# A change to a kernel

A Trainium2 kernel in raw Bass. Each change is traced through the code before it is run; then its result is given, and at the end why.

## The inputs

From the reference program:

~~~python
kernel_name = 'mk_gnn_preln_d4_gnn_r32_426ea2'
~~~

The reference program's inputs, by name, type and shape:

~~~text
x: float32 [3125, 128]
src: int32 [50000]
dst: int32 [50000]
edge_attr_64: float32 [50000, 64]
L0_gnn_W: float32 [128, 128]
L0_gnn_b: float32 [128]
L0_gnn_gamma: float32 [128]
L0_gnn_beta: float32 [128]
L1_gnn_Wq: float32 [128, 128]
L1_gnn_bq: float32 [128]
L1_gnn_Wk: float32 [128, 128]
L1_gnn_bk: float32 [128]
L1_gnn_Wv: float32 [128, 128]
L1_gnn_bv: float32 [128]
L1_gnn_We: float32 [64, 128]
L1_gnn_Wskip: float32 [128, 128]
L1_gnn_bskip: float32 [128]
L1_gnn_g1: float32 [128]
L1_gnn_b1: float32 [128]
L1_gnn_g2: float32 [128]
L1_gnn_b2: float32 [128]
L1_gnn_Wf1: float32 [128, 512]
L1_gnn_bf1: float32 [512]
L1_gnn_Wf2: float32 [512, 128]
L1_gnn_bf2: float32 [128]
L2_gnn_fc1_w: float32 [384, 128]
L2_gnn_attn_l1: float32 [3, 128]
L2_gnn_attn_r1: float32 [3, 128]
L2_gnn_res1_w: float32 [384, 128]
L2_gnn_bias1: float32 [3, 128]
L2_gnn_fc2_w: float32 [128, 384]
L2_gnn_attn_l2: float32 [1, 128]
L2_gnn_attn_r2: float32 [1, 128]
L2_gnn_res2_w: float32 [128, 384]
L2_gnn_bias2: float32 [1, 128]
L3_gnn_Wl0: float32 [128, 128]
L3_gnn_Wr0: float32 [128, 128]
L3_gnn_b0: float32 [128]
L3_gnn_g0: float32 [128]
L3_gnn_be0: float32 [128]
L3_gnn_rm0: float32 [128]
L3_gnn_rv0: float32 [128]
L3_gnn_Wl1: float32 [128, 128]
L3_gnn_Wr1: float32 [128, 128]
L3_gnn_b1: float32 [128]
L3_gnn_g1: float32 [128]
L3_gnn_be1: float32 [128]
L3_gnn_rm1: float32 [128]
L3_gnn_rv1: float32 [128]
~~~

## The kernel

This version passes the check below. Parts that the changes do not touch are left out, as marked.

~~~python
from contextlib import ExitStack
import concourse.bass as bass
import numpy as np
from concourse import mybir
F32 = mybir.dt.float32
BF16 = mybir.dt.bfloat16
I32 = mybir.dt.int32
ALU = mybir.AluOpType
ACT = mybir.ActivationFunctionType
AX_X = mybir.AxisListType.X
P = 128
N, E, D, ED = 3125, 50000, 128, 64
# ... lines 13 to 18 left out
GC = 4
NG = -(-E // (P * GC))
CH = NG * GC
# ... lines 22 to 24 left out
H1, C1 = 8, 16
# ... lines 26 to 31 left out
WEIGHTED = {"attn": (H1, C1, 0.25), "gat1": (H2, D, 1.0), "gat2": (1, D, 1.0)}
# ... lines 33 to 50 left out
NPR = NG // 2
PB = 2 * GC
# ... lines 53 to 67 left out
def groups_by(b):
    return max(0, b - SAME0) * NG // (NB - SAME0)
# ... lines 70 to 72 left out
assert NG % 2 == 0 and CH % QA == 0 and CQ <= P
# ... lines 74 to 77 left out
        self.sem = sem
        self.base = {p: n * i for i, p in enumerate(passes)}
    def at(self, p, i, back=0):
        return self.base[p] + i - back + 1
class RingSignal:
    def __init__(self, sems, passes, dmas=1, n=NG):
# ... lines 84 to 91 left out
    def at(self, p, g, before=0):
        return (g // self.ring + 1 - before) * self.each + self.base[p][g % self.ring]
# ... lines 94 to 99 left out
    def at(self, name, turn=0):
        return self.base + self.index[name] + turn * self.n
def ticks(stages):
    for i in range(-2, NPR + 2):
        for what, per, off in stages:
            n = per * i + off
            if 0 <= n < (NG if per == 2 else NPR):
# ... lines 107 to 109 left out
        self.sem, self.n, self.place, self.seq = sem, 0, {}, {}
# ... lines 111 to 119 left out
    def at(self, stage, name, j=NJ - 1):
        return self.place[stage, name, j]
# ... lines 122 to 125 left out
def gnn_stack_kernel(nc, out, x, src, dst, edge_attr_64, **w):
    ctx = ExitStack()
    with ctx:
# ... lines 129 to 139 left out
        same_hbm = hbm("same_hbm", [NG, P, GC * P], BF16)
        q_tab = hbm("q_tab", [NP, D])
        row_tab = {"attn": hbm("t_attn", [NP, 2 * D]), "gat1": hbm("t_gat1", [NP, D + H2]),
                   "gat2": hbm("t_gat2", [NP, D + 1])}
        adj_hbm = hbm("adj_hbm", [NC, P, KEYS * P], BF16)
        starts = {"attn": hbm("starts_q", [EP + NP, D]), "gat1": hbm("starts_er1", [EP + NP, H2]),
                  "gat2": hbm("starts_er2", [EP + NP, 2])}
        er_tab = {"gat1": hbm("er_gat1", [NP, H2]), "gat2": hbm("er_gat2", [NP, 2])}
        ends = {p: hbm(f"ends_{p}", [EP + P + CH, width(p)]) for p in PASSES}
        ident = sb("ident", [P, P])
# ... lines 150 to 159 left out
        span_m = sb("span_m", [H1, 4, CH])
        spread = sb("spread", [H1, P])
# ... lines 162 to 207 left out
        rec = sb("rec", [P, 2, NT * H1])
# ... lines 209 to 211 left out
        er_all = {"gat1": sb("er_all1", [P, NT, H2]), "gat2": sb("er_all2", [P, NT, 2])}
# ... lines 213 to 220 left out
                at += n
            return got
        arena = sb("arena", [P, 29476])
        agg, scratch = arena[:, 0:10264], arena[:, 10264:21096]
        def place(at, parts, *dims):
            n = int(np.prod(dims))
            letters = "abcd"[:len(dims)]
            return arena[0:parts, at:at + n].rearrange(f"p ({' '.join(letters)}) -> p {' '.join(letters)}",
                                                       **dict(zip(letters, dims)))
        wide_w = H2 * (D + 1)
        row_b = place(0, P, RB, GC, 2 * D)
        q_b = place(9700, P, UNROLL, GC, D)
        er_c = place(9700, P, CH, H2)
        same_f = place(11748, P, RB, GC, P)
        msg = place(15844, P, 4, GC * wide_w)
        o_b = place(22036, P, 2, GC * wide_w)
        at_b = place(25132, P, UNROLL, GC, ED)
        at_t = place(26156, ED, 2, GC * P)
        brk_b = place(27180, PB * H1, UNROLL, P + 1)
        fwd = place(27696, PB * H1, 2, P)
        mx = place(27952, PB * H1, 2, P)
        edge_m = place(28208, PB * H1, NPR, 2)
        prod = place(28306, P, GC, D)
        y_gcn = place(3200, P, NT, D)
        tab_gcn = place(10264, P, NT, 3 * D)
        ht_gcn = place(19864, P, NP)
        q_all = tab_gcn[:, :, 0:D]
        y_attn = place(3400, P, NT, D)
        yt_attn = place(6600, P, NP)
        hid = place(9800, P, FF // P, NP)
        tab_attn = place(22600, P, NT, D + H2)
        tab_gat1 = place(9700, P, NT, D + 1)
        at_gat1 = place(12925, P, H2, NP)
        neg_b = place(22525, P, 2, H2, TURN * P)
        pos_b = place(25597, P, 2, H2, TURN * P)
        first_rows = place(23384, CQ, QA, D)
        er_r = place(23896, CQ, QA, P * H2)
        goes_on = place(25432, CQ, QA, P)
        r_rows = place(9700, CQ, QA, wide_w)
        z_rows = place(11748, CQ, QA, wide_w)
        f_rows = place(13296, CQ, QA, wide_w)
        ex_sb = place(14844, P, 4, CH)
# ... lines 263 to 271 stand in the diff
        adj_v = 2 * KEYS * P // 2
        xs0 = carve(arena, {"xs": (P, (NT, XW), BF16)}, adj_v)["xs"]
        vrow_at = adj_v + NT * XW // 2
        hn = carve(arena, {"hn": (P, (NT, D), F32)}, vrow_at)["hn"]
        work_at = vrow_at + NC * DG * D
        adj = carve(arena, {"adj": (P, (2, KEYS, P), BF16)})["adj"]
        adj_end = adj[:, (NC - 1) % 2, :, :].rearrange("p k s -> p (k s)")[:, 0:KEYS * LAST]
        early_steps = carve(arena, {"es": (P, (NC, P), I32), "ed": (P, (NC, P), I32), "key_i": (P, (NC, P), I32),
                                    "lo_s": (P, (NC, P), F32)}, vrow_at)
        es, ed, key_i, lo_s = (early_steps[k] for k in ("es", "ed", "key_i", "lo_s"))
        look = carve(arena, {"cmp": (P, (NC, CH - 1), F32), "val_i": (P, (CH,), I32), "val_f": (P, (CH,), F32),
                             }, 8000)
        cmp, val_i, val_f = (look[k] for k in ("cmp", "val_i", "val_f"))
        work = carve(arena, {"iota_rep": (P, (P, BATCH), BF16), "lo_t": (P, (NC, P), BF16), "key_t": (P, (NC, P), BF16),
                             "hot_e": (P, (3, P, BATCH), BF16), "hot_k": (P, (3, KEYS, BATCH), BF16),
                             "dst_row": (P, (UNROLL, GC, P), I32)}, work_at)
        iota_rep, lo_t, key_t, hot_e, hot_k, dst_row = (
            work[k] for k in ("iota_rep", "lo_t", "key_t", "hot_e", "hot_k", "dst_row"))
        block_i = dst_row[:, 0, :, :].rearrange("p k e -> p (k e)")[:, 0:CH]
        hist_at = work_at + P * BATCH // 2 + NC * P
        hists = carve(arena, {"hot_lo": (P, (2, P, WIDE), BF16), "hot_hi": (P, (2, NT, WIDE), BF16)}, hist_at)
        hot_lo, hot_hi = hists["hot_lo"], hists["hot_hi"]
        agg_t = carve(arena, {"agg_t": (P, (NP,), F32)})["agg_t"]
        ring_at = 25 * (D + 1) + 7
        ring = carve(arena, {"ring": (P, (RING, HI * DG * P), BF16)}, ring_at)["ring"]
        late_v = ring_at + RING * HI * DG * P // 2
        late = carve(arena, {"v_parts": (P, (3, UNITS, D), BF16), "v_rows": (P, (2, DG, D), F32),
                             "xs": (P, (NT, 3, D), BF16), "sel": (P, (SEL_W,), BF16)}, late_v)
        v_parts, v_late, xs1, sel_late = (late[k] for k in ("v_parts", "v_rows", "xs", "sel"))
        part2 = carve(arena, {"part2": (P, (NT, D), F32)}, late_v)["part2"]
        v_early = carve(arena, {"v_rows": (P, (NC, DG, D), F32)}, vrow_at)["v_rows"]
        sels = carve(arena, {"sel": (P, (SEL_W,), F32), "sel_b": (P, (SPAN_AT[NC],), BF16)}, work_at)
        sel_early, sel_b = sels["sel"], sels["sel_b"]
        by_dl = place(3200, DG, NGRP, DG)
        sel_of = {"gcn": sel_early, "sage1": sel_late, "sage2": sel_late}
        xs_of = {"gcn": xs0, "sage1": xs1, "sage2": xs1}
        prep = carve(agg, {k: (CQ, (QA, P), dt) for k, dt in (("src_r", I32), ("dst_r", I32), ("prev_r", I32),
                                                              ("src_rf", F32), ("dst_rf", F32), ("brk_r", F32))}
                     | {"part_i": (P, (2, CH), I32),
                        "lo_f": (P, (CH,), BF16), "hi_f": (P, (CH,), BF16)})
        src_r, dst_r, prev_r, src_rf, dst_rf, brk_r = (prep[k] for k in ("src_r", "dst_r", "prev_r", "src_rf", "dst_rf", "brk_r"))
        part_i, lo_f, hi_f = (prep[k] for k in ("part_i", "lo_f", "hi_f"))
# ... lines 314 to 317 left out
        logit = sb("logit", [P, 2, PB * H1])
        dif = sb("dif", [P, 2, PB * H1])
# ... lines 320 to 327 left out
        def bank(b, n=1):
            return ps[:, b * BANK:(b + n) * BANK]
# ... lines 330 to 343 left out
        starts_in = RingSignal([sem(f"starts_in{i}") for i in range(4)], ("attn",))
        attr_in = RingSignal([sem(f"attr_in{i}") for i in range(4)], ("attn",))
        brk_in = RingSignal([sem(f"brk_in{i}") for i in range(4)], wp, n=NPR)
# ... lines 347 to 350 left out
        same_done = Count(sem("same_done"), ("gcn",), NG)
# ... lines 352 to 371 left out
        attr_t_done = Count(sem("attr_t_done"), ("attn",), NG)
        attr_sb_done = Count(sem("attr_sb_done"), ("attn",), NG)
        e_done = Count(sem("e_done"), ("attn",), NG)
        kve_done = Count(sem("kve_done"), ("attn",), NG)
        prod_done = Count(sem("prod_done"), wp, NG)
        logit_done = Count(sem("logit_done"), wp, NG)
        logit_t_done = Count(sem("logit_t_done"), wp, NPR)
        fwd_done = Count(sem("fwd_done"), wp, NPR)
        max_done = Count(sem("max_done"), wp, NPR)
        max_t_done = Count(sem("max_t_done"), wp, NPR)
        kept_done = Count(sem("kept_done"), wp, NPR)
        dif_done = Count(sem("dif_done"), wp, NPR)
        exp_done = Count(sem("exp_done"), wp, NPR)
        msg_done = Count(sem("msg_done"), wp, NG)
        same_f_done = Count(sem("same_f_done"), wp, NG)
        sum_done = Count(sem("sum_done"), wp, NG)
        evac_done = Count(sem("evac_done"), wp, NG)
        dst_done = Count(sem("dst_done"), ("attn",), NG)
        edge_m_ps = sem("edge_m_ps")
        span_dve, span_exp, span_set = sem("span_dve"), sem("span_exp"), sem("span_set")
# ... lines 392 to 417 left out
        pe_o.lay("gat1", ("feat", 3), ("lin", 1), ("tr", 0), apart=("feat",))
        act_o.lay("gat1", ("neg", 1), ("pos", 1), ("ex", 1), ("tc", 0))
        dve_o.lay("gat1", ("den", 0), ("rec", 0), ("num", 0), ("elu", 2), ("out", 3), apart=("out",))
        act_o.lay("gat2", ("sda", 0), ("mid", 1), ("apa", 0), ("hi", 0))
        dve_o.lay("gat2", ("den", 0), ("rec", 0), ("num", 0), ("yr", 0), ("xad", 0), ("bna", 0), ("aga", 0), ("r1", 1),
# ... lines 423 to 434 left out
        chain("prep", ["consts", "pads", "iota_f", "look_lt", "look_sum", "look_ps", "look_i",
                       "sort_pool", "sort_dve", "sort_pe", "cast",
                       "cols", "cols_i"])
        for p in ("gcn",) + PASSES + ("sage1", "sage2"):
            if p in WEIGHTED:
                chain("s_" + p, ["firsts"] if p == "attn" else ["er_in", "er_scan", "er_ps", "er_sb"])
                chain("x_" + p, ["z_in", "r_out"])
        def own_chain(name, names):
            return Steps(names, 0), sem(name)
        sort_c, s_sort = own_chain("s_sort", ["in", "hist", "pre", "pre_sb", "tot", "rank"])
        bits_c, s_bits = own_chain("s_bits", ["and", "lo", "hi", "brk", "brk2"])
        ln_c, s_ln = own_chain("s_ln", ["sum", "neg", "sq", "sd", "rs", "nm", "h"])
        out_c, s_out = own_chain("s_out", ["read", "max", "sqrt", "recip"])
        bnd_c, s_bnd = own_chain("s_bnd", ["ps", "sb", "link", "cont"])
        wt_c, s_wts = own_chain("s_wts", ["ps", "sb"])
        bn_c, s_bn = own_chain("s_bn", ["var", "sd", "rs", "a", "b1", "b2", "b3"])
        in_c, s_in = own_chain("s_in", ["ps", "by_dl", "tiny", "read", "cum_ps", "tot", "cum", "max", "scan", "ex", "last"])
        norm_c, s_norm = own_chain("s_norm", ["sqrt"])
        idx_c, s_idx = own_chain("s_idx", ["nz", "end", "end_ii", "end_xor", "end_f", "end_m", "end_i",
                                           "blk_i", "blk_f", "start", "inner", "blk_m", "blk_n", "gi_m", "gi",
                                           "st_i", "st_x", "st_f", "id_f", "st_d", "st_m", "st_n", "start_i"])
        s_apart_act, s_apart_dve, s_apart_pool, s_apart_sp, s_apart_pe = (
            sem(f"s_apart_{e}") for e in ("act", "dve", "pool", "sp", "pe"))
        def apart(eng, own):
            eng.sem_inc(own, 1)
        block = ctx.enter_context(nc.Block())
        def bc(ap, shape):
            return ap.to_broadcast(shape)
        def tiles(ap, j):
            return ap[:, TURNS[j][0]:TURNS[j][1], :]
        def count(j):
            return TURNS[j][1] - TURNS[j][0]
        def part(ap, t):
            return ap[:, t * P:(t + 1) * P]
        def split_of(j, s):
            return xs0[:, TURNS[j][0]:TURNS[j][1], s * D:(s + 1) * D]
        def split_at(order, b):
            return [(step, j) for step, j in order.seq["n0"]
                    if SPLIT_AT[step] + 3 * j // 2 == b]
        def nodes_of(ap, j):
            return ap[..., TURNS[j][0] * P:TURNS[j][1] * P]
        def units(ch):
# ... lines 477 to 482 stand in the diff
            heads, cols, _ = WEIGHTED[p]
            return 1 if p == "attn" else heads
        cols_of, at_cols = {}, 0
        for p in PASSES:
            cols_of[p] = at_cols
            at_cols += col_chunks(p) + 1
        def col_at(p, ch):
            return cols_of[p] + ch + 1
        SPAN_STEPS = 5
        span_of, at_span = {}, 0
        for p in PASSES:
            span_of[p] = at_span + SPAN_STEPS
            at_span += SPAN_STEPS + 3 * (col_chunks(p) + 1)
        def span_end(p):
            return span_of[p]
        scatters = {p: (i + 1) * 16 * NT for i, p in enumerate(PASSES)}
        firsts = {p: (i + 1) * 16 * QA for i, p in enumerate(PASSES)}
        stores = {p: 16 * 2 * NJ * (i + 1) for i, p in enumerate(PASSES)}
        def agg_at(p, j):
            return 16 * count(j) * (PASSES.index(p) + 1)
        @block.sync
        def _(sp):
            loads = [0]
            def load(dst_ap, src_ap):
                sp.dma_start(dst_ap, src_ap).then_inc(s_load, 16)
                loads[0] += 16
            def landed():
                sp.wait_ge(s_load, loads[0])
            sp.wait_ge(s_ends, 1)
            def edges(o, n):
                sp.dma_start(o, n).then_inc(s_edge_r, 16)
            by_row = lambda v, n: v.rearrange("(a t e) -> t a e", a=n, e=P)
            row_of_blocks = lambda v: v.rearrange("(t e) -> t e", e=P)
            tail = E % P
            edges(dst_r[:, 0:3, :], by_row(dst[0:3 * CQ * P], 3))
            edges(prev_r[:, 1:3, :], by_row(dst[CQ * P - 1:3 * CQ * P - 1], 2))
            edges(prev_r[1:CQ, 0, :], row_of_blocks(dst[P - 1:CQ * P - 1]))
            edges(prev_r[0:1, 0, 1:P], dst[0:P - 1].rearrange("(t e) -> t e", t=1))
            sp.wait_ge(s_edge_r, EDGE_R)
            def listed(o, i):
                sp.dma_start(o, i).then_inc(s_edges, 16)
            listed(edst[P:P + E].rearrange("(a n) -> a n", a=16), dst.rearrange("(a n) -> a n", a=16))
# ... lines 525 to 591 left out
            for g in range(NG):
                store_same(g)
                if g + UNROLL < NG:
# ... lines 595 to 597 left out
                elif g in (71, 73):
                    p = ("gat1", "gat2")[(g - 71) // 2]
# ... lines 600 to 628 left out
            def edge_pass(p):
# ... lines 630 to 649 left out
                def load_breaks(i):
                    if i >= UNROLL:
                        sp.wait_ge(max_done.sem, max_done.at(p, i, UNROLL))
                    v = breaks[i * PB:(i + 1) * PB, 0:P + 1].rearrange("k (a e) -> k a e", a=1)
                    sp.dma_start(brk_b[0:PB * heads, i % UNROLL, :],
                                 v.to_broadcast([PB, heads, P + 1])).then_inc(brk_in.of(i), 16)
# ... lines 656 to 668 left out
                for g in range(NG):
# ... lines 670 to 672 left out
                for g in (NG - 2, NG - 1):
# ... lines 674 to 687 left out
                store_row(node_rows(row_tab["attn"], j), tiles(tab_gcn, j)[:, :, D:3 * D])
            edge_pass("attn")
            for j in range(NJ):
                sp.wait_ge(dve_o.sem, dve_o.at("attn", "el", j))
                store_row(node_rows(row_tab["gat1"], j), tiles(tab_attn, j))
                store_row(node_rows(er_tab["gat1"], j), tiles(er_all["gat1"], j))
            edge_pass("gat1")
            for j in range(NJ):
                sp.wait_ge(feat_out, TURNS[j][1])
                store_row(node_rows(row_tab["gat2"], j), tiles(tab_gat1, j))
                store_row(node_rows(er_tab["gat2"], j), tiles(er_all["gat2"], j))
            edge_pass("gat2")
# ... lines 700 to 718 left out
        def _(pool):
# ... lines 720 to 722 left out
            g.memset(ident[:, :], 0.0)
# ... lines 724 to 740 left out
            g.affine_select(out=ident[:, :], in_=ident[:, :], compare_op=ALU.not_equal, fill=1.0, base=0,
# ... lines 742 to 746 left out
            with pool.If(unsorted_pool > 0):
# ... lines 748 to 763 left out
                with pool.Fori(0, NG) as i:
# ... lines 765 to 786 left out
                pool.wait_ge(s_sort_dma, 16 * (5 + NG * (3 * GC + 1) + 3))
# ... lines 788 to 825 left out
            def bb(j):
                shift_rows("attn", y_attn, "gb", rows["L1_gnn_b2"][:, :])(j)
                if j >= 2:
                    pool.wait_ge(dve_o.sem, dve_o.at("attn", "el", j - 2))
                    scatter("gat1", j - 2)
            def edge_pass(p):
# ... lines 832 to 838 left out
                for n in range(NG):
# ... lines 840 to 843 left out
                    if n >= RB:
                        pool.wait_ge(rows_in.of(n), rows_in.at(p, n, 1))
                        pool.wait_ge(msg_done.sem, msg_done.at(p, n, RB))
# ... lines 847 to 863 left out
            for j in range(NJ - 2, NJ):
                pool.wait_ge(dve_o.sem, dve_o.at("attn", "el", j))
                scatter("gat1", j)
            edge_pass("gat1")
            for j in range(NJ):
                pool.wait_ge(feat_out, TURNS[j][1])
                scatter("gat2", j)
            edge_pass("gat2")
        @block.scalar
        def _(act):
# ... lines 874 to 970 left out
            def edge_pass(p):
# ... lines 972 to 983 left out
                def keep_max(i):
                    act.wait_ge(max_done.sem, max_done.at(p, i))
                    copy(edge_m[0:PB * heads, i, :], mx[0:PB * heads, i % 2, ::P - 1]).then_inc(kept_done.sem, 1)
                def exps(i):
# ... lines 988 to 992 left out
                    if p != "attn":
                        a.activation(bank(0)[:, 0:PB * heads], dif[:, i % 2, 0:PB * heads], ACT.Exp, scale=scale)
# ... lines 995 to 1004 left out
                def evac(g):
# ... lines 1006 to 1008 left out
                    s = bank(4, 4 if p == "gat1" else 2).rearrange("p (k c) -> p k c", k=GC)[:, :, 0:W]
# ... lines 1010 to 1023 left out
                a.activation(ex_h[0:heads, :, :], ex_h[0:heads, :, :], ACT.Exp, scale=scale).then_inc(span_exp, 1)
# ... lines 1025 to 1086 left out
                    act.wait_ge(pe_o.sem, pe_o.at("attn", f"f{o}", j))
# ... lines 1088 to 1097 left out
            edge_pass("gat1")
            def heads_copy(j):
                act.wait_ge(pe_o.sem, pe_o.at("gat1", "tr", j))
                copy(nodes_of(at_gat1, j), bank(0, 3).rearrange("p (h n) -> p h n", h=H2)[:, :, 0:count(j) * P])\
                    .then_inc(act_o.sem, 1)
            def one_side(o, sign):
                def step(j):
                    act.wait_ge(pe_o.sem, pe_o.at("gat1", "lin", j))
                    if j >= 2:
                        act.wait_ge(dve_o.sem, dve_o.at("gat1", "elu", j - 2))
# ... lines 1108 to 1114 left out
            def ex(j):
                act.wait_ge(act_o.sem, act_o.at("gat1", "neg", j))
                v = neg_b[:, j % 2, :, 0:count(j) * P]
                a.activation(v, v, ACT.Exp, scale=-1.0).then_inc(act_o.sem, 1)
            in_turns(act_o, "gat1", tc=heads_copy, neg=one_side(neg_b, -1.0), pos=one_side(pos_b, 1.0), ex=ex)
            edge_pass("gat2")
# ... lines 1121 to 1130 left out
            in_turns(act_o, "gat2", sda=deviation("gat2", 0, "aga"), mid=middle("gat2"),
                     apa=normed("gat2", 0, "nma", x_sb, h_sb, ACT.Relu), hi=high("gat2", act_o, "apa"))
# ... lines 1133 to 1148 left out
        def _(pe):
            mm = nc.tensor.matmul
            c = chains["prep"]
            pe.wait_ge(s_steps, c.at("look_ps"))
            mm(ps[0:1, 0:1], falls[:, :], ones[0:CQ, 0:1], start=True, stop=True).then_inc(s_steps, 1)
            pe.wait_ge(s_steps, c.at("sort_pool"))
            unsorted_pe = pe.value_load(unsorted_i[0:1, 0:1], min_val=0, max_val=EP)
            with pe.If(unsorted_pe > 0):
                for step, mat in (("pre", upper), ("tot", ones)):
                    pe.wait_ge(s_sort, sort_c.at(step))
                    for n0 in range(0, NP, BANK):
                        n1 = min(n0 + BANK, NP)
                        i = mm(ps[:, n0:n1], mat[:, :], held[:, n0:n1], start=True, stop=True)
# ... lines 1162 to 1164 left out
            for a in range(QA):
                mm(ps[:, a * CQ:(a + 1) * CQ], src_rf[:, a, :], ident[0:CQ, 0:CQ], start=True, stop=True)
                i = mm(ps[:, BANK + a * CQ:BANK + (a + 1) * CQ], dst_rf[:, a, :], ident[0:CQ, 0:CQ], start=True, stop=True)
            i.then_inc(s_steps, 1)
            pe.wait_ge(s_steps, c.end)
            mm(ps[:, 2 * BANK:2 * BANK + CH], bc(ident[:, 0:1], [P, P]), dst_f[:, :], start=True, stop=True)\
                .then_inc(last_ps, 1)
            for a in range(QA):
                mm(ps[0:CQ, 6 * BANK + 400 + a:6 * BANK + 401 + a], dst_f[:, a * CQ:(a + 1) * CQ], ident[:, P - 1:P],
                   start=True, stop=True)
            mm(ps[0:H1, 6 * BANK:6 * BANK + CH], bc(ident[:, P - 1:P], [P, H1]), dst_f[:, :], start=True, stop=True)
            mm(ps[0:H1, 7 * BANK + 64:7 * BANK + 64 + CH], bc(ident[:, 0:1], [P, H1]), dst_f[:, :], start=True, stop=True)\
                .then_inc(s_bnd, 1)
            pe.wait_ge(step_cmp, 1)
            for turn in range(HTURNS):
                slot, n = turn % 2, min(WIDE, CH - turn * WIDE)
                pe.wait_ge(s_hot, turn + 1)
                for k in range(n):
                    i = mm(bank(7)[:, 0:NT], hot_lo[:, slot, :, k], hot_hi[:, slot, :, k],
# ... lines 1184 to 1186 left out
            def keys_of(c0, c1, lo_bank, key_bank):
                for tile, b in ((lo_s, lo_bank), (key_i, key_bank)):
                    for ch in range(c0, c1):
                        at = b * BANK + (ch - c0) * P
                        i = nc.tensor.transpose(ps[:, at:at + P], tile[:, ch, :].bitcast(F32) if tile is key_i else tile[:, ch, :],
                                                ident[:, :])
                    i.then_inc(keys_ps, 1)
            keys_of(0, SOON, 0, 1)
            def spmm(ch, dl):
# ... lines 1196 to 1202 left out
                for t in range(NT):
                    lhs = adj[:, ch % 2, t * DG + dl, :] if ch < NC - 1 else adj_end[:, t * P:(t + 1) * P]
                    i = mm(bank(4 + n % 4)[:, 0:3 * D + 1], lhs, xs0[:, t, 0:3 * D + 1], start=t == 0, stop=t == NT - 1)
                i.then_inc(spmm_done, 1)
            pe.wait_ge(keys_t, 2)
            for b in range(NB):
# ... lines 1209 to 1211 left out
                for e in range(BATCH):
                    at = (b % 2 * 2 + e // 4) * BANK + e % 4 * KEYS
                    i = mm(ps[:, at:at + KEYS], hot_e[:, b % 3, :, e], hot_k[:, b % 3, :, e], start=True, stop=True)
# ... lines 1215 to 1222 left out
            def degrees(ch):
                for half in range(2):
                    a0, a1 = max(SPAN[ch][0], half * HALF), min(SPAN[ch][1], (half + 1) * HALF)
                    if a0 < a1:
                        off = SPAN_AT[ch] - SPAN[ch][0]
                        g0 = half * HALF
                        i = mm(bank(2 + half)[0:DG, a0 - g0:a1 - g0], vdeg[:, ch, :], sel_b[:, off + a0:off + a1],
# ... lines 1230 to 1245 left out
            def in_degrees():
                pe.wait_ge(s_in, in_c.at("tiny"))
                for t in range(NT):
                    m = min(P, NGRP * DG - t * P)
                    i = mm(bank(7)[0:m, t:t + 1], by_dl[:, :, :].rearrange("d g e -> d (g e)")[:, t * P:t * P + m],
                           ones[0:DG, 0:1], start=True, stop=True)
                i.then_inc(s_in, 1)
            def in_sums():
                pe.wait_ge(s_in, in_c.at("cum_ps"))
                mm(bank(6)[:, 0:NT], upper[:, :], deg[:, 1, :], start=True, stop=True)
                mm(bank(6)[:, 32:32 + NT], ones[:, :], deg[:, 1, :], start=True, stop=True).then_inc(s_in, 1)
            def pick(i, p):
# ... lines 1258 to 1262 left out
                for half in range(2):
# ... lines 1264 to 1266 left out
                    for dl in range(DG):
# ... lines 1268 to 1277 left out
                        for ch in use:
# ... lines 1279 to 1284 left out
                            for s, l in enumerate(lhs):
                                i_ = mm(bank(half * 4 + dl)[:, a0 - g0:a1 - g0], l, sel_of[p][:, off + a0:off + a1],
# ... lines 1287 to 1290 left out
            def stream(i):
                for n, (ch, t0, t1) in enumerate(PIECE):
                    u = i * NPIECE + n
                    pe.wait_ge(adj_in[u % RING], 16 * (u // RING + 1))
                    if ch == 0:
                        stage = "gat2" if i == 0 else "sage1"
# ... lines 1297 to 1299 left out
                    for t in range(t0, t1):
                        for dl in range(DG if ch < NC - 1 else 1):
                            at = ((t - t0) * DG + dl if ch < NC - 1 else t - t0) * P
                            m = mm(bank(ch % 2 * 4 + dl)[:, 0:3 * D], ring[:, u % RING, at:at + P],
                                   xs1[:, t, :, :].rearrange("p s c -> p (s c)"), start=t == 0, stop=t == NT - 1)
                    m.then_inc(spmm_done, 1)
            def edge_pass(p):
                W = width(p)
                heads, cols, _ = WEIGHTED[p]
                kh = PB * heads
                n_er = starts[p].shape[1]
                if p in er_all:
                    cs = chains["s_" + p]
                    pe.wait_ge(s_steps, cs.at("er_ps"))
                    for a in range(QA):
                        for h in range(n_er):
                            i = nc.tensor.transpose(ps[:, h * BANK + a * CQ:h * BANK + (a + 1) * CQ],
                                                    er_r[:, a, h:P * n_er:n_er], ident[0:CQ, 0:CQ])
                    i.then_inc(s_steps, 1)
                    pe.wait_ge(s_steps, cs.end)
                def attr_t(g):
                    pe.wait_ge(attr_in.of(g), attr_in.at(p, g))
                    if g >= 1:
                        pe.wait_ge(attr_sb_done.sem, attr_sb_done.at(p, g, 1))
                    for k in range(GC):
                        i = nc.tensor.transpose(bank(0)[0:ED, k * P:(k + 1) * P], at_b[:, g % UNROLL, k, :], ident[:, :])
                    i.then_inc(attr_t_done.sem, 1)
                def edge_terms(g):
                    pe.wait_ge(attr_sb_done.sem, attr_sb_done.at(p, g))
                    if g >= 2:
                        pe.wait_ge(kve_done.sem, kve_done.at(p, g, 2))
                    for k in range(GC):
                        i = mm(bank((1, 6)[g % 2])[:, k * D:(k + 1) * D], at_t[:, g % 2, k * P:(k + 1) * P], w_e[:, :],
                               start=True, stop=True)
                    i.then_inc(e_done.sem, 1)
                def dst_rows(g):
                    pe.wait_ge(same_f_done.sem, same_f_done.at(p, g))
                    if g >= 2:
                        pe.wait_ge(prod_done.sem, prod_done.at(p, g, 2))
                    pe.wait_ge(starts_in.of(g), starts_in.at(p, g))
                    for k in range(GC):
                        i = mm(bank((3, 7)[g % 2])[:, k * D:(k + 1) * D], same_f[:, g % RB, k, :],
                               q_b[:, g % UNROLL, k, :], start=True, stop=True)
                    i.then_inc(dst_done.sem, 1)
                def logit_t(i):
                    pe.wait_ge(logit_done.sem, logit_done.at(p, 2 * i + 1))
                    if i >= 1:
                        pe.wait_ge(fwd_done.sem, fwd_done.at(p, i, 1))
                    nc.tensor.transpose(bank(2)[0:kh, 0:P], logit[:, i % 2, 0:kh], ident[:, :])\
                        .then_inc(logit_t_done.sem, 1)
                def max_t(i):
                    pe.wait_ge(max_done.sem, max_done.at(p, i))
                    if i >= 1:
# ... lines 1353 to 1359 stand in the diff
                    if g >= 1:
                        pe.wait_ge(evac_done.sem, evac_done.at(p, g, 1))
                    for k in range(GC):
                        o = bank(4 + k)[:, 0:W] if p == "gat1" else bank(4 + k // 2)[:, (k % 2) * 256:(k % 2) * 256 + W]
                        i = mm(o, same_f[:, g % RB, k, :], msg[:, g % 4, k * W:(k + 1) * W], start=True, stop=True)
                    i.then_inc(sum_done.sem, 1)
                if p == "attn":
                    ticks([(logit_t, 1, -1), (sums, 2, -4), (attr_t, 2, 2), (edge_terms, 2, 1), (dst_rows, 2, 1),
# ... lines 1368 to 1379 stand in the diff
                        pe.wait_ge(span_dve, span_end(p))
                        pe.wait_ge(evac_done.sem, evac_done.at(p, NG - 1))
                    else:
                        pe.wait_ge(col_ex, col_at(p, ch - 1) - PASSES.index(p) - 1)
                    for e in range(4):
                        if p == "attn":
                            lhs = spread[:, :]
                        else:
                            lhs = bc(ident[0:heads, ch - 1:ch], [heads, P])
                        i = mm(bank(4 + e)[:, 0:CH], lhs, ex_h[0:heads, e, :], start=True, stop=True)
                    i.then_inc(spread_ps, 1)
                def cols_in(ch):
                    if ch == 0:
                        pe.wait_ge(span_set, PASSES.index(p) + 1)
                        pe.wait_ge(s_steps, chains["x_" + p].at("r_out"))
                    elif ch >= 2:
                        pe.wait_ge(col_done, col_at(p, ch - 1))
                    for s, t in enumerate((z_rows, f_rows)):
                        for a in range(QA):
                            if ch == 0:
                                o, src_v = bank(s)[0:heads, a * CQ:(a + 1) * CQ], t[:, a, heads * cols:W]
                            elif p == "attn":
                                o, src_v = bank(2 + s)[:, a * CQ:(a + 1) * CQ], t[:, a, 0:heads * cols]
                            else:
                                o, src_v = bank(2 + s)[:, a * CQ:(a + 1) * CQ], t[:, a, (ch - 1) * cols:ch * cols]
                            i = nc.tensor.transpose(o, src_v, ident[0:CQ, 0:CQ])
                    i.then_inc(col_ps, 1)
                def back(ch):
                    pe.wait_ge(col_done, col_at(p, ch))
                    if ch >= 2:
                        pe.wait_ge(col_out, col_at(p, ch - 2))
                    for a in range(QA):
                        if ch == 0:
                            i = nc.tensor.transpose(bank(0)[0:CQ, a * heads:(a + 1) * heads],
                                                    t_den[0:heads, a * CQ:(a + 1) * CQ], ident[0:heads, 0:heads])
                        else:
                            i = nc.tensor.transpose(bank(ch % 2)[0:CQ, a * P:(a + 1) * P],
                                                    t_col[:, ch - 1, a * CQ:(a + 1) * CQ], ident[:, :])
                    i.then_inc(col_back, 1)
                spread_of(1)
                cols_in(0)
# ... lines 1421 to 1426 left out
            def transposed(stage, src, b, after, free):
                def step(j):
                    after(j)
                    free(j)
                    for k, t in enumerate(range(*TURNS[j])):
                        i = nc.tensor.transpose(part(bank(b(j)), k), src[:, t, :], ident[:, :])
# ... lines 1433 to 1446 left out
            def weights_turned():
                pe.wait_ge(s_wt, WTS)
                for i in range(16):
                    mm(bank(4 + i // 4)[:, i % 4 * D:(i % 4 + 1) * D], raw[:, i, :], ident[:, :], start=True, stop=True)
                for h in range(H2):
                    for l in range(2):
                        mm(bank(2)[:, l * H2 + h:l * H2 + h + 1], raw[:, h, :], a1[:, l, h:h + 1], start=True, stop=True)
                    i = mm(bank(3)[:, 2 * h:2 * h + 2], raw[:, 6 + h, :], a2[:, :], start=True, stop=True)
                i.then_inc(s_wts, 1)
            def lin(j):
                of_act("gcn", "scl", 2)(j)
                for k, t in enumerate(range(*TURNS[j])):
                    i = mm(part(bank(j % 2), k), part(agg_t, t), w0[:, :], start=True, stop=True)
# ... lines 1460 to 1464 left out
            def qkv(j):
                of_act("gcn", "hc")(j)
                of_dve("gcn", "skp", 1)(j)
                for k, t in enumerate(range(*TURNS[j])):
                    i = mm(bank(4 + k), part(ht_gcn, t), w_qkvs[:, :], start=True, stop=True)
# ... lines 1470 to 1475 left out
            def ffn1(o):
                def step(j):
                    of_act("attn", "yc")(j)
                    of_act("attn", f"g{o}", 1)(j)
                    mm(bank(1 + o)[:, 0:count(j) * P], w_f1[:, o * P:(o + 1) * P], nodes_of(yt_attn, j), start=True, stop=True)\
                        .then_inc(pe_o.sem, 1)
                return step
            def ffn2(j):
                of_act("attn", "g3")(j)
                of_dve("attn", "z", 1)(j)
                for k, t in enumerate(range(*TURNS[j])):
                    for o in range(4):
                        i = mm(part(bank(5), k), part(hid[:, o, :], t), w_f2[:, o, :], start=o == 0, stop=o == 3)
                i.then_inc(pe_o.sem, 1)
            def elr(j):
                of_act("attn", "hc")(j)
                of_dve("attn", "el", 1)(j)
                for k, t in enumerate(range(*TURNS[j])):
                    i = mm(bank(7)[:, k * 6:(k + 1) * 6], part(h_flat, t), u1[:, :, :].rearrange("p l h -> p (l h)"),
# ... lines 1495 to 1499 left out
            edge_pass("gat1")
            def heads_t(j):
                of_dve("gat1", "num")(j)
                of_act("gat1", "tc", 1)(j)
                for h in range(H2):
                    for k, t in enumerate(range(*TURNS[j])):
                        i = nc.tensor.transpose(part(bank(h), k), agg_of("gat1")[:, t, h * D:(h + 1) * D], ident[:, :])
                i.then_inc(pe_o.sem, 1)
            def heads_lin(j):
                of_act("gat1", "tc")(j)
                of_act("gat1", "pos", 1)(j)
                for h in range(H2):
                    o = bank(3 + h)[:, 0:count(j) * P]
                    mm(o, fc1_t[:, h, :], nodes_of(at_gat1[:, h, :], j), start=True, stop=False)
                    i = mm(o, res1_t[:, h, :], nodes_of(h_flat, j), start=False, stop=True)
                i.then_inc(pe_o.sem, 1)
            def feat(j):
                of_dve("gat1", "elu")(j)
                for k, t in enumerate(range(*TURNS[j])):
                    if t >= 2:
                        pe.wait_ge(feat_out, t - 1)
                    for h in range(H2):
                        i = mm(bank(6 + t % 2)[:, 0:2 * D + 2], part(pos_b[:, j % 2, h, :], k), w2[:, h, :],
                               start=h == 0, stop=h == H2 - 1)
                    i.then_inc(feat_in, 1)
            in_turns(pe_o, "gat1", tr=heads_t, lin=heads_lin, feat=feat)
            edge_pass("gat2")
            for i, p in enumerate(("sage1", "sage2")):
                stream(i)
                pick(1 + i, p)
                def node_lin(name, after, lhs, b, rhs, freed):
                    def step(j):
                        after(j)
                        freed(j)
                        for k, t in enumerate(range(*TURNS[j])):
                            m = mm(part(bank(b), k), lhs(j, k, t), rhs, start=True, stop=True)
# ... lines 1536 to 1543 left out
        def _(dve):
# ... lines 1545 to 1665 left out
                def at(t):
                    return t[:, c0:c1, :]
# ... lines 1668 to 1693 left out
            v.tensor_copy(dst_fl[:, 0, :], bank(6)[0:H1, 0:CH])
            v.tensor_copy(dst_fl[:, 1, :], bank(7)[0:H1, 64:64 + CH]).then_inc(s_bnd, 1)
# ... lines 1696 to 1726 left out
            def spans(k):
# ... lines 1728 to 1733 left out
                else:
                    dve.wait_ge(s_bnd, bnd_c.end)
                    ts(span_m[:, 2:4, :], span_m[:, 0:2, :], -1.0, BIG, ALU.add, ALU.mult)
                    v.tensor_copy(spread[:, :].rearrange("h (g c) -> h g c", c=C1),
                                  bc(ident[0:H1, 0:H1].rearrange("h (g c) -> h g c", c=1), [H1, H1, C1]))
# ... lines 1739 to 1818 left out
            for half in range(2):
                i = tt(by_dl[:, half * HALF:(half + 1) * HALF, :],
                       bc(bank(2 + half)[0:DG, 0:HALF].rearrange("d (g e) -> d g e", e=1), [DG, HALF, DG]),
                       bc(ident[0:DG, 0:DG].rearrange("d (g e) -> d g e", g=1), [DG, HALF, DG]), ALU.mult)
# ... lines 1823 to 1891 left out
            def edge_pass(p):
                W = width(p)
                heads, nc_, _ = WEIGHTED[p]
                kh = PB * heads
                def terms(g):
# ... lines 1897 to 1909 left out
                    else:
                        er0 = 0 if p == "gat1" else 1
# ... lines 1912 to 1927 left out
                def maxima(i):
# ... lines 1929 to 1933 left out
                    b = brk_b[0:kh, i % UNROLL, :]
                    v.tensor_tensor_scan(fwd[0:kh, s, :], b[:, 0:P], bank(2)[0:kh, 0:P][:, ::-1], -BIG, ALU.add, ALU.max)\
                        .then_inc(fwd_done.sem, 1)
                    dve.wait_ge(fwd_done.sem, fwd_done.at(p, i))
                    if i >= 2:
                        dve.wait_ge(max_t_done.sem, max_t_done.at(p, i, 2))
                        dve.wait_ge(kept_done.sem, kept_done.at(p, i, 2))
                    v.tensor_tensor_scan(mx[0:kh, s, :], b[:, P:0:-1], fwd[0:kh, s, ::-1], -BIG, ALU.add, ALU.max)\
                        .then_inc(max_done.sem, 1)
                def difs(i):
                    dve.wait_ge(max_t_done.sem, max_t_done.at(p, i))
                    if i >= 2:
                        dve.wait_ge(exp_done.sem, exp_done.at(p, i, 2))
                    tt(dif[:, i % 2, 0:kh], logit[:, i % 2, 0:kh], bank(2)[:, 256:256 + kh], ALU.subtract)\
                        .then_inc(dif_done.sem, 1)
                def messages(g):
                    r = g % RB
                    dve.wait_ge(exp_done.sem, exp_done.at(p, g // 2))
                    m = msg[:, g % 4, 0:GC * W].rearrange("p (k c) -> p k c", k=GC)
                    e = m[:, :, heads * nc_:W].rearrange("p k (h c) -> p k h c", c=1)
                    if p != "attn":
                        e = bank(0)[:, g % 2 * GC * heads:(g % 2 + 1) * GC * heads]
                        e = e.rearrange("p (k h c) -> p k h c", k=GC, c=1)
                    e = bc(e, [P, GC, heads, nc_])
                    if p == "attn":
                        rows_v = row_b[:, r, :, D:2 * D].rearrange("p k (h c) -> p k h c", h=heads)
                    else:
                        rows_v = bc(row_b[:, r, :, 0:D].rearrange("p k (h c) -> p k h c", h=1), [P, GC, heads, D])
                    tt(m[:, :, 0:heads * nc_].rearrange("p k (h c) -> p k h c", h=heads), rows_v, e, ALU.mult).then_inc(msg_done.sem, 1)
                if p != "attn":
                    cs, n = chains["s_" + p], starts[p].shape[1]
                    dve.wait_ge(s_steps, cs.at("er_scan"))
                    dve.wait_ge(s_firsts, firsts[p])
                    v.tensor_copy(er_r[:, :, (P - 1) * n:P * n], first_rows[:, :, 0:n])
                    ts(goes_on[:, :, :], goes_on[:, :, :], 0.0, None, ALU.is_equal).then_inc(er_flag, 1)
                    dve.wait_ge(er_flag, PASSES.index(p))
                    for a in range(QA):
                        for h in range(n):
                            er_h = er_r[:, a, h:P * n:n][:, ::-1]
                            last = v.tensor_tensor_scan(er_h, goes_on[:, a, :], er_h, 0.0, ALU.mult, ALU.add)
                    last.then_inc(s_steps, 1)
                    dve.wait_ge(s_steps, cs.end)
                ticks([(maxima, 1, -1), (terms, 2, 0), (difs, 1, -1), (terms, 2, 1), (messages, 2, -2), (messages, 2, -1)])
                k0 = span_end(p) - SPAN_STEPS
# ... lines 1978 to 1987 stand in the diff
                tt(ex(0)[:, 0:1], R[:, 0:1], R[:, 0:1], ALU.subtract)
                tt(ex(3)[:, 0:1], R[:, 0:1], R[:, 0:1], ALU.subtract)
                tt(ex(1), last_v, R, ALU.subtract)
                v.tensor_copy(M[:, 0:1], lpen[:, 0:1])
                tt(M[:, 1:CH], R[:, 0:CH - 1], lpen[:, 1:CH], ALU.add).then_inc(span_dve, 1)
                after(2)
                tt(M, M, first_v, ALU.max).then_inc(span_dve, 1)
                after(3)
                tt(ex(2), first_v, M, ALU.subtract)
                tt(ex(3)[:, 1:CH], R[:, 0:CH - 1], M[:, 1:CH], ALU.subtract).then_inc(span_dve, 1)
                after(4)
                ts(ex_h[0:heads, :, :], ex_h[0:heads, :, :], 0.0, None, ALU.min).then_inc(span_set, 1)
                dve.wait_ge(span_exp, PASSES.index(p) + 1)
                tt(ex_h[0:heads, ::3, :], ex_h[0:heads, ::3, :], span_m[0:heads, 0:2, :], ALU.mult).then_inc(span_dve, 1)
                after(5)
                steps = 5
                for ch in range(col_chunks(p) + 1):
                    if ch == 0:
                        e, z, f = ex_h[0:heads, :, :], bank(0)[0:heads, 0:CH], bank(1)[0:heads, 0:CH]
                        u, sc, t = u_den[0:heads, :], s_den[0:heads, :], t_den[0:heads, :]
                    else:
                        e, z, f = ex_sb[:, :, :], bank(2)[:, 0:CH], bank(3)[:, 0:CH]
                        u, sc, t = u_col[:, :], s_col[:, :], t_col[:, ch - 1, :]
                        dve.wait_ge(col_ex, col_at(p, ch) - PASSES.index(p) - 1)
                    dve.wait_ge(col_ps, col_at(p, ch))
                    tt(u, e[:, 1, :], z, ALU.mult)
                    tt(t, e[:, 2, :], f, ALU.mult).then_inc(span_dve, 1)
                    after(steps + 1)
                    v.tensor_tensor_scan(sc, e[:, 0, :], u, 0.0, ALU.mult, ALU.add).then_inc(span_dve, 1)
                    after(steps + 2)
                    tt(u[:, 1:CH], e[:, 3, 1:CH], sc[:, 0:CH - 1], ALU.mult).then_inc(span_dve, 1)
                    after(steps + 3)
                    tt(t[:, 1:CH], t[:, 1:CH], u[:, 1:CH], ALU.add).then_inc(col_done, 1)
                    dve.wait_ge(col_done, col_at(p, ch))
                    steps += 3
            def fb(row, j, n=D):
                return bc(row.rearrange("p (a c) -> p a c", a=1), [P, count(j), n])
            def stats(stage, k, x_in, after):
                def step(j):
                    dve.wait_ge(dve_o.sem, dve_o.at(stage, after, j))
                    for t in range(*TURNS[j]):
                        i = v.bn_stats(bn[:, k, t, :], x_in[:, t, :])
# ... lines 2030 to 2096 left out
                    o = tiles(y_attn, j).rearrange("p k (h c) -> p k h c", h=heads) if p == "attn" else n
# ... lines 2098 to 2100 left out
            def el(j):
                dve.wait_ge(pe_o.sem, pe_o.at("attn", "elr", j))
                el_v = bank(7)[:, 0:count(j) * 2 * H2].rearrange("p (k l h) -> p k l h", l=2, h=H2)
                v.tensor_copy(tiles(tab_attn, j)[:, :, D:D + H2], el_v[:, :, 0, :])
                v.tensor_copy(tiles(er_all["gat1"], j), el_v[:, :, 1, :]).then_inc(dve_o.sem, 1)
            def zed(j):
                dve.wait_ge(dve_o.sem, dve_o.at("attn", "bf", j))
# ... lines 2108 to 2121 left out
            edge_pass("gat1")
            def elu(j):
                dve.wait_ge(act_o.sem, act_o.at("gat1", "ex", j))
# ... lines 2125 to 2127 left out
            def tables(j):
                for t in range(*TURNS[j]):
# ... lines 2130 to 2132 left out
                    v.tensor_copy(er_all["gat2"][:, t, :], f[:, D:D + 2])
                    tt(h_sb[:, t, :], f[:, D + 2:2 * D + 2], rows["L2_gnn_bias2"][:, :], ALU.add).then_inc(feat_out, 1)
            in_turns(dve_o, "gat1", **weighted("gat1"), elu=elu, out=tables)
            edge_pass("gat2")
# ... lines 2137 to 2149 left out
            in_turns(dve_o, "gat2", **weighted("gat2"),
                     yr=by_turn(dve_o, "gat2", "num", lambda j: tiles(agg_of("gat2"), j)[:, :, 0:D],
                                lambda j: tiles(agg_of("gat2"), j)[:, :, 0:D], on(h_sb), ALU.add),
                     xad=by_turn(dve_o, "gat2", "yr", on(x_sb), lambda j: tiles(agg_of("gat2"), j)[:, :, 0:D], on(x_sb), ALU.add),
                     bna=stats("gat2", 0, x_sb, "xad"), aga=joined("gat2", 0, "bna"), rsa=inverse("gat2", 0, "sda"),
                     nma=offset("gat2", 0, "rsa"), r1=split1("gat2", "hi"), r2=split2("gat2"))
# ... lines 2156 to 2209 left out
~~~

## The check

Each version is built for the chip and then run in the instruction-level simulator with its race detector on. The run must end, and the outputs must be finite and agree with the reference within bounds. A version can fail by a data race, a semaphore race, a deadlock, NaN or inf, wrong values, a read of memory that it has not written, or a refusal by the build. The simulator fills memory that was never written with NaN and refuses most reads of bytes that still belong to an earlier tile. The race detector takes semaphore waits and drains, with what follows from them, as order. Queue order serves between TensorE's matmuls and transposes, except in the row-tile case below; on another engine it does not order a compute instruction's write after an earlier compute instruction's read, whatever the distance. It also counts as data races, when nothing orders them, two engines on one PSUM bank and 32-partition quadrant, reads included; two matmuls from different row tiles of one tiling mode into one bank and quadrant; and two Pool instructions in which different Q7 cores both read or both write the same 16 partitions, the cores being counted from each operand's start partition. A wait on an engine's compute instruction covers its earlier compute instructions. Most reads of SBUF or PSUM bytes last written under another tensor's name are refused, padding included.

## Change 1, to the kernel above

~~~diff
--- before.py
+++ after.py
@@ -263,9 +263,9 @@
         u_col = place(16412, P, CH)
         s_col = place(16804, P, CH)
         t_col = place(17196, P, H2, CH)
-        ex_h = place(18372, H1, 4, CH)
-        run_m = place(19940, H1, CH)
-        top_m = place(20332, H1, CH)
+        ex_h = place(0, H1, 4, CH)
+        run_m = place(1568, H1, CH)
+        top_m = place(1960, H1, CH)
         u_den = place(20724, H1, CH)
         s_den = place(21116, H1, CH)
         t_den = place(21508, H1, CH)
@@ -477,6 +477,7 @@
             return slice(ch * DG, ch * DG + (DG if ch < NC - 1 else 1))
         def rows_of(ch):
             return v_late[:, ch % 2, 0:(DG if ch < NC - 1 else 1), :]
+        EDGE_BANKS = {"attn": (0, 1), "gat1": (1, 3), "gat2": (1, 3)}
         def agg_of(p):
             return agg[:, 0:NT * width(p)].rearrange("p (t c) -> p t c", t=NT)
         def col_chunks(p):
@@ -1353,7 +1354,16 @@
                         pe.wait_ge(dif_done.sem, dif_done.at(p, i, 1))
                     nc.tensor.transpose(bank(2)[:, 256:256 + kh], mx[0:kh, i % 2, :], ident[0:kh, 0:kh])\
                         .then_inc(max_t_done.sem, 1)
+                def block_maxima():
+                    pe.wait_ge(kept_done.sem, kept_done.at(p, NPR - 1))
+                    for s in range(2):
+                        for k in range(PB):
+                            i = mm(bank(EDGE_BANKS[p][s])[0:heads, k:CH:PB], ident[0:kh, k * heads:(k + 1) * heads],
+                                   edge_m[0:kh, :, s], start=True, stop=True)
+                    i.then_inc(edge_m_ps, 1)
                 def sums(g):
+                    if g == NG - 2:
+                        block_maxima()
                     pe.wait_ge(msg_done.sem, msg_done.at(p, g))
                     if p != "attn":
                         pe.wait_ge(same_f_done.sem, same_f_done.at(p, g))
@@ -1368,12 +1378,6 @@
                            (max_t, 1, -1), (sums, 2, -3), (attr_t, 2, 3), (edge_terms, 2, 2), (dst_rows, 2, 2)])
                 else:
                     ticks([(logit_t, 1, -1), (sums, 2, -4), (max_t, 1, -1), (sums, 2, -3)])
-                pe.wait_ge(kept_done.sem, kept_done.at(p, NPR - 1))
-                for s in range(2):
-                    for k in range(PB):
-                        i = mm(bank(s)[0:heads, k:CH:PB], ident[0:kh, k * heads:(k + 1) * heads], edge_m[0:kh, :, s],
-                               start=True, stop=True)
-                i.then_inc(edge_m_ps, 1)
                 def spread_of(ch):
                     if ch == 1:
                         pe.wait_ge(span_exp, PASSES.index(p) + 1)
@@ -1978,10 +1982,11 @@
                 def after(n):
                     dve.wait_ge(span_dve, k0 + n)
                 cont, link, cpen, lpen = (span_m[0:heads, k, :] for k in range(4))
-                last_v, first_v = bank(0)[0:heads, 0:CH], bank(1)[0:heads, 0:CH]
+                last_v, first_v = (bank(b)[0:heads, 0:CH] for b in EDGE_BANKS[p])
                 R, M = run_m[0:heads, :], top_m[0:heads, :]
                 ex = lambda k: ex_h[0:heads, k, :]
                 dve.wait_ge(edge_m_ps, PASSES.index(p) + 1)
+                dve.wait_ge(msg_done.sem, msg_done.at(p, NG - 1))
                 v.tensor_tensor_scan(R, cpen, last_v, -BIG, ALU.add, ALU.max).then_inc(span_dve, 1)
                 after(1)
                 tt(ex(0)[:, 1:CH], R[:, 0:CH - 1], R[:, 1:CH], ALU.subtract)
~~~

### Trace

1. Hunks in order.
 - (a) `ex_h`, `run_m` and `top_m` move from arena columns 18372, 19940 and 20332 to 0, 1568 and 1960, on partitions 0-7.
 - (b) New `EDGE_BANKS`: attn (0, 1), gat1 and gat2 (1, 3).
 - (c) `block_maxima` is defined and called inside `sums` at g = NG-2.
 - (d) The old block after `ticks` goes, with its `kept_done` wait.
 - (e) DVE takes `last_v`, `first_v` from the new banks and gains a wait on `msg_done` NG-1.

2. Sizes. NG = ceil(50000/512) = 98, CH = 392, NPR = 49, PB = 8. `ex_h` needs 4*392 = 1568 columns, so 0-1567. `run_m` is 1568-1959 and `top_m` 1960-2351, with no overlap among them. They lie over `row_b`, whose slots are GC*2D = 1024 columns: slots 0, 1 and part of 2. They also lie over `agg`. All are views of `arena`, so no tensor name changes.

3. Does DVE overwrite `row_b` while it is still read? The printed readers are `messages` on DVE (`rows_v`), with `terms` partly omitted. The first write is the scan into R, at column 1568. Before it comes `dve.wait_ge(msg_done.sem, msg_done.at(p, NG - 1))`, which covers the last message and the earlier DVE instructions. Queue order alone would not serve for write-after-read, so this added wait is what closes it.

4. Can a gather DMA into `row_b` still be landing? Pool refills a slot only after `msg_done.at(p, n, RB)`, and every group's rows must be in before its message. The consumer's wait on `rows_in` is in the omitted part of `terms`; that part is unchanged. Gathers of the next pass need the row table, which is built from this pass's aggregates, thus after all uses of `ex_h`.

5. Does anything fill `agg` over `ex_h` before its last reader? The last readers are `spread_of` on PE (ch-th spread), DVE's den chunk and ACT's exponential. The aggregates need the fixed-up rows `r_rows`, which come from `back(ch)` for every chunk. `back` waits on `col_done`, DVE reaches it only after `col_ex` for that chunk, and that follows the spread matmuls. The gather's own waits are left out, but the data it must deliver includes those rows.

6. Are all `ex_h` bytes written before being read? ex(0) gets column 0 and 1:CH; ex(1) and ex(2) are whole; ex(3) gets column 0 and 1:CH. The `min` reads `ex_h[0:heads]` after `after(4)`. M gets column 0 and 1:CH, R is whole. Nothing unwritten is read.

7. Timing of `block_maxima`. `ticks` runs i from -2 to 50. `sums` with offset -4 gives g = 96 at i = 50, and offset -3 gives 97 there. On PE, `logit_t(48)` and `max_t(48)` are at i = 49, so both are queued before the new wait on `kept_done` 48. That needs ACT's `keep_max(48)`, which needs DVE's `maxima(48)` at i = 49, which needs `logit_t(48)`. No link needs sums(96). Could ACT put keep_max(48) behind evac(96)? ACT's tick list is left out. evac(96) follows sums(96), which needs exps(48) from the same ACT queue; keep_max(48) becomes ready before the `dif` that exps(48) consumes. The printed lines show no cycle.

8. Attn, banks 0 and 1. Bank 0 was written by `attr_t`, last g = 97 at i = 48 or 47; `edge_terms(97)` on PE waited `attr_sb_done` 97, so its reader is done. Bank 1 last held `edge_terms(96)`. Its reader is the kve step; PE's `logit_t(48)` waited on `logit_done` 97, which comes after the products that need that kve. At i = 50 no attr_t or edge_terms remains. The trailing sums use banks 4 and 5 while DVE may read 0 and 1: separate banks.

9. Gat, banks 1 and 3. Bank 0 holds the live exponentials that `messages` reads until 97, so the old choice of 0 would clash at this earlier point; 1 and 3 avoid it. Bank 2 holds logits and maxima. Gat1 sums use banks 4-7, gat2 banks 4-5. The er transposes use banks up to 2 at pass start, and PE waited `cs.end`, after their copy and scan. Within the gat edge passes, bank 3 has no other printed user before `cols_in(1)`.

10. Reuse of 1 and 3 afterwards. `cols_in(0)` writes banks 0 and 1 after `span_set`. DVE's reads of `last_v` and `first_v` precede `span_set` through `after(2)` to `after(4)`, and `msg_done` 97 precedes too, so bank 0's readers are done. `cols_in(1)` has no wait of its own and writes banks 2 and 3, but PE already passed `span_set` in `cols_in(0)`. Both banks are free by then.

11. The removed block sat after all sums. What did DVE's `edge_m_ps` wait formerly imply? It implied that sums, the PE readers of `msg` (15844-22036), were finished. The old `ex_h`, `run_m`, `top_m` lay inside `msg`; the new ones do not. Still inside `msg` are `u_col`, `s_col`, `t_col`, `u_den`, `s_den`, `t_den`. DVE writes them only after `col_ps`, incremented by `cols_in`, which is queued on PE behind every sums. `ex_sb` is written from `spread_ps` banks, behind `evac_done` NG-1. Those remain ordered.

12. Matmul legality and values. The output `k:CH:PB` has 49 columns, matching `edge_m[0:kh, :, s]` with kh 64, 24 or 8, all starting at partition 0. Each `start=True` clears bits, not data, as the Trainium skill's PSUM page states, so the eight interleaved column sets in a bank survive. `edge_m` is complete after `kept_done` 48. `edge_m_ps` still rises once per pass, matching `PASSES.index(p) + 1`. The scan has one PSUM input, which is legal.

13. Weighing. The riskiest new access is DVE's write of R and `ex_h` over `row_b`, closed by the `msg_done` wait at NG-1; next is the early use of the banks, closed by `EDGE_BANKS` and `span_set`. Residual risk lies in ACT's omitted tick order and the omitted gather waits. The forecast is that the version passes.

Verdict before the run: it passes the check (chance of passing: 82 in 100).

### Result

The version passed the check. It also gave the right result on a Trainium2 chip.

## Why change 1 passed

A near version failed with a data race:

~~~text
RaceCondition: Single-core race (core 0)
READ(arena) without proper synchronization with prior op WRITE(arena) which is DVE instruction #2159, but this READ is only synchronized with DVE instructions through #2157.
Prior Instruction I-28542 : DVE TensorTensor wait:S[span_dve]>=12 out=[dt.float32@arena_set+18373:[[29476, 3], [1, 391]]] in=[dt.float32@arena_set+19940:[[29476, 3], [1, 391]], dt.float32@arena_set+19941:[[29476, 3], [1, 391]]] op=AluOpType.subtract 
[cut]
~~~

From that version to this one:

~~~diff
--- before.py
+++ after.py
@@ -264,7 +264,7 @@
         s_col = place(16804, P, CH)
         t_col = place(17196, P, H2, CH)
-        ex_h = place(18372, H1, 4, CH)
-        run_m = place(19940, H1, CH)
-        top_m = place(20332, H1, CH)
+        ex_h = place(0, H1, 4, CH)
+        run_m = place(1568, H1, CH)
+        top_m = place(1960, H1, CH)
         u_den = place(20724, H1, CH)
         s_den = place(21116, H1, CH)
@@ -1987,4 +1987,5 @@
                 ex = lambda k: ex_h[0:heads, k, :]
                 dve.wait_ge(edge_m_ps, PASSES.index(p) + 1)
+                dve.wait_ge(msg_done.sem, msg_done.at(p, NG - 1))
                 v.tensor_tensor_scan(R, cpen, last_v, -BIG, ALU.add, ALU.max).then_inc(span_dve, 1)
                 after(1)
~~~

The risk is the scratch that DVE fills as soon as `edge_m_ps` rises. `block_maxima` runs at `g == NG - 2`, so that semaphore no longer covers `sums(96)` and `sums(97)`, which still read `msg`.

The near version kept `ex_h` at 18372. Slot 97 % 4 = 1 of `msg` spans 15844 + 1548 = 17392 to 18939 in gat1. The message's write, 391 columns from 18373 on 3 partitions, is `ex(0)[:, 1:CH]` with three heads, hence gat1; `span_dve` >= 12 fits its `after(1)`, 11 + 1. The message cuts off the reader; likely it is the `sums(97)` matmul. Being ordered through #2157 only would fit its wait on `msg_done` 97.

`ex_h = place(0, H1, 4, CH)` and its two neighbours remove that overlap. They now lie on `row_b` slots 0 to 2, and `messages(96)` and `messages(97)` read slots 0 and 1. The checker's stated rule is that queue order outside TensorE does not order a write after an earlier read. `dve.wait_ge(msg_done.sem, msg_done.at(p, NG - 1))` supplies that order. The new place without this wait was not run.

In the kernel before the change, `edge_m_ps` was raised after all `sums`, which protected the old place.

The trace in hindsight. Steps 3 and 11 decided it: the wait that guards `row_b`, and the old scratch lying inside `msg` once the block precedes the last sums. Step 8's "last g = 97 at i = 48 or 47" is a slip; with `(attr_t, 2, 3)`, 2i + 3 = 97 gives i = 47 only. Step 5's "only after `col_ex` for that chunk" is false for chunk 0: the printed `dve.wait_ge(col_ex, ...)` stands in the `else` branch, and at `ch == 0` DVE reads `ex_h` itself after `col_ps`. Neither slip changes the outcome. Steps 4, 5 and 7 rested partly on left-out gather waits and ACT's tick order, and step 8 on the omitted kve reader. The pass settles these doubts for the checker; the chip run shows a right result there.

To carry over. When a semaphore's producer is moved ahead of other work on its engine, list the buffers that the later work still reads and check what the released engine writes over them. If scratch is moved to escape this, check the new place's last readers too, including those on the writing engine.
